# A change to a kernel

A Trainium2 kernel in raw Bass. Each change is traced through the code before it is run; then its result is given, and at the end why.

## The inputs

The reference program's inputs, by name, type and shape:

~~~text
L0_attn_x: float32 [16, 512, 256]
L0_attn_w_qkv: float32 [768, 256]
L0_attn_b_qkv: float32 [768]
L0_attn_w_proj: float32 [256, 256]
L0_attn_b_proj: float32 [256]
L0_attn_pos_independent: float32 [64, 2]
L0_ffn_kernel: bfloat16 [256, 256]
L0_ffn_input_scale: float32 [1]
L0_ffn_kernel_scale: float32 [1]
L0_ffn_bias: bfloat16 [256]
~~~

## The kernel

This version passes the check below. Parts that the changes do not touch are left out, as marked.

~~~python
import itertools
from contextlib import ExitStack
import numpy as np
import concourse.bass as bass
from concourse import mybir
P = 128
B, T, C = 16, 512, 256
H, HD = 16, 16
TT = T // P
CT = C // P
G = 4
HU = H // G
# ... lines 13 to 16 left out
SLOTS = 12
CHUNKS = 12
ROW = G * SLOTS
WJ = [T - P * j for j in range(TT)]
# ... lines 21 to 45 left out
KINDS = ("PV", "MT", "QK", "V", "FF", "PJ", "T")
ORDER = [(KINDS[kind], i) for _, kind, i in sorted((at, kind, i) for kind, ats in enumerate(
    (PV_AT, MT_AT, QK_AT, V_AT, FF_AT, PJ_AT, [T_AT, T_AT])) for i, at in enumerate(ats))]
assert len(ORDER) % 2 == 0
MISC_BANK = {job: n % 2 for n, job in enumerate(ORDER)}
MASKED = -1.0e30
LEAST = -3.0e38
Q_HI, K_HI = slice(0, 2), slice(0, 3, 2)
Q_LO, K_LO = 2, 1
# ... lines 55 to 65 left out
def due(jobs, g, k, lag=0):
    return [i for i, (jg, jk) in enumerate(jobs) if SLOTS * jg + jk == SLOTS * g + k - lag]
# ... lines 68 to 75 left out
def build(nc, x, w_qkv, b_qkv, w_proj, b_proj, pos, ffn_w, s_in, s_k, ffn_b, feat_q, feat_k, out):
    with ExitStack() as ctx:
# ... lines 78 to 81 left out
        def sem(name):
            return ctx.enter_context(nc.semaphore(name))
# ... lines 84 to 88 left out
        XH = sb("xnT_hi", [P, CT, T], F32R)
        XL = sb("xnT_lo", [P, CT, T], F32R)
        QKP = sb("qk_parts", [P, 2, ROWS, 2, T], F32R)
        VA = sb("v_ones", [P, TT, H, HD, 2], F32)
        VS = sb("v_rows", [P, TT, C], F32)
        OT = sb("out_T", [P, T], F32)
        AS = sb("attn", [P, 2, CT, T], F32)
        DEN = sb("denominators", [P, T // 8], F32)
        RDEN = sb("denominators_inv", [P, T // 8], F32)
        AH = sb("attn_hi", [P, CT, T], F32R)
        AL = sb("attn_lo", [P, CT, T], F32R)
        XB = sb("xnT_bf16", [P, CT, T], BF16)
        QZ = sb("quant_work", [P, 2, CT, T], F32)
        QT, QM = QZ[:, 0], QZ[:, 1]
        QE = XN[:, :, :].rearrange("p t c -> p (t c)").rearrange("p (a n) -> p a n", n=T)
        XQ = sb("xq", [P, CT, T], BF16)
# ... lines 105 to 114 left out
        WH = sb("w_qkvT_hi", [P, CT, 3 * C], F32R)
        WL = sb("w_qkvT_lo", [P, CT, 3 * C], F32R)
        PH = sb("w_projT_hi", [P, CT, C], F32R)
        PL = sb("w_projT_lo", [P, CT, C], F32R)
        KQ = sb("ffn_w_q", [P, CT, C], BF16)
        IDF = sb("ident_f32", [P, P], F32)
# ... lines 121 to 132 left out
        RB = QE
# ... lines 134 to 141 left out
        SB_ = [ps(f"score_{i}", [P, 512]) for i in "abc"]
        STB = [ps(f"scoreT_{i}", [P, 512]) for i in "abc"]
# ... lines 144 to 187 left out
        max_loaded = [sem(f"max{g}_in_stack") for g in range(G)]
        s_ready = sem("scores_in_psum")
        max_done = sem("chunk_max_done")
        mh_done = sem("max_hi_written")
        mt_ready = sem("max_T_in_psum")
        mts_ready = sem("max_T_written")
        st_ready = sem("scoresT_in_psum")
        exp_done = sem("exp_done")
        mask_done = sem("probs_masked")
        pv_done = sem("pv_done")
        ot_ready = sem("out_T_written")
        ot_stored = [sem(f"out_T{i}_regrouped") for i in range(2)]
        den_loaded = [sem(f"denominators{i}_regrouped") for i in range(2)]
# ... lines 201 to 207 stand in the diff
        v_ready = sem("v_in_psum")
        vs_ready = sem("v_rows_written")
        va_ready = sem("v_beside_ones")
        qt_done = sem("quant_t_done")
        qz_done = sem("quant_over_done")
        qk_magic = sem("quant_guard_done")
        qe_done = sem("quant_exponent_done")
        qm_done = sem("quant_magic_done")
        qr_done = sem("quant_rounded")
        xq_ready = sem("xq_ready")
        ff_ready = sem("ffn_in_psum")
        y1_ready = sem("y1_written")
        y2_ready = sem("y2_written")
        xp_ready = sem("x_plus_bias")
        xy_ready = sem("x_plus_ffn")
        pj_ready = sem("proj_in_psum")
        out_ready = sem("out_written")
        out_stored = sem("out_stored")
        def probs(g, j):
            if j == 0:
                o, w, at = HU * T * (g % 2), T, slice(0, T)
            elif j == 1:
                o, w, at = 2 * HU * T, WJ[1], slice(0, WJ[1])
            else:
                o, w, at = 2 * HU * T + HU * WJ[1], WJ[2] + WJ[3], slice(0, WJ[2]) if j == 2 else slice(WJ[2], WJ[2] + WJ[3])
            return PROBS[:, o:o + HU * w].rearrange("p (h n) -> p h n", h=HU)[:, :, at]
        def by_pairs(a):
            return a.rearrange("p (i j) -> p j i", j=4)
        def pair_rows(u):
            return slice(u % 4, P, 4)
        def head_rows(h):
            return slice(64 * (h % 2) + h // 2, 64 * (h % 2) + 64, 4)
        def qk_part(m, part):
            at = ((Q_HI, Q_LO), (K_HI, K_LO))[m % 2][part]
            return QKP[:, m // 2, at, m % 2, :]
# ... lines 243 to 249 left out
        def rows_of(h):
            return slice(64 * (h % 2), 64 * (h % 2) + 64), h // 2
        def max_rows(g, h):
            o, u = 64 * (h % 2), (HU * g + h) // 2
            if g < 2:
                return EXT[o + 32:o + 34, u, 0, :].bitcast(F32)
            return STK[o + 11:o + 16:4, u, 0, :].bitcast(F32)
        def send_max(eng, g, heads=range(HU)):
            for h in heads:
                eng.dma_start(max_rows(g, h), MTS[2 * TT * h:2 * TT * h + 2 * TT, g % 2, :].bitcast(F32)) \
                    .then_inc(max_loaded[g], 16)
        def wait_alone(eng, always, *pairs):
            held = [(s, v if isinstance(v, int) else eng.compute_val(v)) for s, v in pairs]
            eng.wait_ge(*always)
            for s, v in held:
                eng.wait_ge(s, v)
        def send_attn(eng, b, g):
# ... lines 267 to 272 stand in the diff
        def x_slot(b):
            return X[:, bass.ds(b % 4, 1), :, :].rearrange("p o t c -> p (o t) c")
        block = ctx.enter_context(nc.Block())
        @block.sync
        def _(sp):
            def load_x(b):
                sp.dma_start(x_slot(b), x[bass.ds(b, 1), :, :].rearrange("o (t p) c -> p (o t) c", p=P)) \
                    .then_inc(x_loaded, 16)
            def load_stack(b, g):
                for u in (2 * g, 2 * g + 1):
                    sp.dma_start(STK[:, u, :, :].bitcast(F32), QKP[pair_rows(u), u // 4, :, :, :].bitcast(F32)) \
                        .then_inc(stack_loaded[g], 16)
            def load_max(b, g):
                sp.wait_ge(mts_ready, 4 * b + g + 1)
                send_max(sp, g)
            def regroup(b, g, early):
                if g == 0 and not early:
                    wait_alone(sp, (w_loaded, 16), (al_ready, b), (rc_ready, b), (ot_ready, 4 * b + g + 1))
                else:
                    sp.wait_ge(ot_ready, 4 * b + g + 1)
                send_attn(sp, b, g)
            def store_recips(b):
                wait_alone(sp, (w_loaded, 16), (rc_ready, b + 1), (rb_loaded, 32 * (b + 1)))
                sp.dma_start(recips.rearrange("h (e j) -> (h e) j", e=8), RDEN[:, :]).then_inc(rc_stored, 16)
            def spread_recips(b, last):
                if not last:
                    wait_alone(sp, (w_loaded, 16), (rc_stored, 16 * (b + 1)), (t_ready, 2 * (b + 3)))
                else:
                    sp.wait_ge(rc_stored, 16 * (b + 1))
                    sp.wait_ge(qm_done, 2 * B)
# ... lines 303 to 321 stand in the diff
            load_x(0)
            sp.dma_start(w_raw[:, 0:4, :], w_qkv[0:2 * C, :].rearrange("(m p) c -> p m c", p=P)).then_inc(w_loaded, 16)
            sp.dma_start(w_raw[:, 4:6, :], w_qkv[2 * C:3 * C, :].rearrange("(m p) c -> p m c", p=P)) \
                .then_inc(wv_loaded, 16)
            sp.dma_start(BQ[:, 4:6], b_qkv[2 * C:3 * C].rearrange("(m p) -> p m", p=P),
                         allow_slow_non_contiguous=True).then_inc(small_loaded, 16)
            sp.dma_start(SC[:, 0:1], s_in.partition_broadcast(P)).then_inc(small_loaded, 16)
            sp.dma_start(SC[:, 1:2], s_k.partition_broadcast(P)).then_inc(small_loaded, 16)
            sp.dma_start(BP[:, :], b_proj.partition_broadcast(P)).then_inc(small_loaded, 16)
            sp.dma_start(BF[:, :], ffn_b.partition_broadcast(P)).then_inc(small_loaded, 16)
            sp.dma_start(wp_raw, w_proj.rearrange("(m p) c -> p m c", p=P)).then_inc(small_loaded, 16)
            sp.dma_start(kern_raw, ffn_w.rearrange("(m p) c -> p m c", p=P)).then_inc(small_loaded, 16)
            sp.wait_ge(x_loaded, 16)
# ... lines 335 to 345 left out
            for u, loaded in enumerate((first_pair, stack_loaded[0])):
# ... lines 347 to 353 left out
            def store_out(b):
                sp.wait_ge(out_ready, 2 * (b + 1))
                sp.dma_start(out[bass.ds(b - 1, 1), :, :].rearrange("o (t p) c -> p (o t) c", p=P),
                             x_slot(b + 3)).then_inc(out_stored, 16)
            def body(b, first, last, load):
                if not first:
                    sp.wait_ge(st_ready, ROW * b)
# ... lines 361 to 367 left out
                if load:
                    if not first:
                        sp.wait_ge(out_stored, 16 * b)
# ... lines 371 to 374 left out
                if not last:
                    wait_alone(sp, (w_loaded, 16), (st_ready, ROW * b + SLOTS),
# ... lines 377 to 382 left out
                if not last:
                    wait_alone(sp, (w_loaded, 16), (st_ready, ROW * b + 2 * SLOTS))
                    load_stack(b + 1, 1)
                load_max(b, 3)
                regroup(b, 1, first)
                if not last:
                    wait_alone(sp, (w_loaded, 16), (st_ready, ROW * b + 3 * SLOTS),
                               (ql_ready, 4 * (b + 1) + 4))
                    load_stack(b + 1, 2)
                if not last:
                    load_max(b + 1, 0)
                regroup(b, 2, first)
                if not first and not last:
                    store_out(b)
            body(0, True, False, True)
            with sp.Fori(1, B - 2) as b:
# ... lines 399 to 414 stand in the diff
            bank_read = [None, None]
            def done(kind, i, b):
                return {"V": (vs_ready, 2 * b + i + 3), "T": (xl_ready, 2 * b + i + 5),
                        "QK": (ql_ready, 4 * b + i + 5), "FF": (y1_ready, 2 * b + i + 1),
                        "PV": (ot_ready, 4 * b + (i + 1) % G), "PJ": (out_ready, 2 * b + i + 1), "MT": (mts_ready, 4 * b + i + 2)}[kind]
            def misc(kind, i, b):
                n = MISC_BANK[kind, i]
                if bank_read[n]:
                    pe.wait_ge(*bank_read[n])
                bank_read[n] = done(kind, i, b)
                return MBS[n]
            def split3(o, a, b_, n):
                (ah, al), (bh, bl) = a, b_
                for ct in range(CT):
                    for i, (l, r) in enumerate(((ah, bh), (ah, bl), (al, bh))):
                        last = mm(o, l(ct), r(ct), start=(ct == 0 and i == 0), stop=(ct == CT - 1 and i == 2))
                return last
            def job_T(b, ct):
                if ct == 0:
                    pe.wait_ge(xn_ready, TT * (b + 1))
                bank = misc("T", ct, b - 2)
                for t in range(TT):
                    last = nc.tensor.transpose(bank[:, P * t:P * t + P], XN[:, t, P * ct:P * ct + P], IDF[:, :])
                last.then_inc(t_ready, 1)
            def job_QK(b, m):
# ... lines 440 to 442 left out
                bank = misc("QK", m, b - 1)
                split3(bank[:, :], (lambda ct: WH[:, ct, col:col + P], lambda ct: WL[:, ct, col:col + P]),
                       (lambda ct: XH[:, ct, :], lambda ct: XL[:, ct, :]), T).then_inc(qk_ready, 1)
            def by_tokens(bank, i, ah, al, bh, bl):
                for t in (2 * i, 2 * i + 1):
                    o = bank[:, C * (t % 2):C * (t % 2) + C]
# ... lines 449 to 451 left out
            def job_V(b, i):
                by_tokens(misc("V", i, b - 1), i, XH, XL, lambda ct: WH[:, ct, 2 * C:3 * C], lambda ct: WL[:, ct, 2 * C:3 * C]) \
                    .then_inc(v_ready, 1)
            def job_PJ(b, i):
                if i == 0:
                    pe.wait_ge(al_ready, b + 2)
                by_tokens(misc("PJ", i, b + 1), i, AH, AL, lambda ct: PH[:, ct, :], lambda ct: PL[:, ct, :]).then_inc(pj_ready, 1)
            def job_FF(b, i):
# ... lines 460 to 462 left out
                bank = misc("FF", i, b)
                for t in (2 * i, 2 * i + 1):
                    for ct in range(CT):
                        last = mm(bank[:, C * (t % 2):C * (t % 2) + C], XQ[:, ct, P * t:P * t + P], KQ[:, ct, :],
                                  start=(ct == 0), stop=(ct == CT - 1))
                last.then_inc(ff_ready, 1)
            def job_MT(b, g):
                pe.wait_ge(mh_done, 4 * b + g + 1)
                bank = misc("MT", (g - 1) % G, b if g else b - 1)
                for part, ident in enumerate((IDF, NID)):
                    last = mm(bank[0:HU * 2 * TT, 0:P], MX[:, g % 2, 32 * part:32 * part + 32], ident[:, :],
                              start=(part == 0), stop=(part == 1))
                last.then_inc(mt_ready, 1)
            def scores(b, g, c, n=None):
                early = n is not None
                n = CHUNKS * g + c if n is None else n
                rows, u = rows_of(HU * g + (c % 4 ^ 1))
                if c == 0 and not early:
                    pe.wait_ge(stack_loaded[g], 32 * (b + 1))
                if n >= 3 or not early:
                    pe.wait_ge(max_done, ROW * b + n - 2)
                o = 0
                for qt in QUERY_TILES[c]:
                    w = P * (qt + 1)
                    last = mm(SB_[n % 3][:, o:o + w], STK[rows, u, 0, P * qt:P * qt + P], STK[rows, u, 1, 0:w],
# ... lines 488 to 492 left out
            def scores_T(b, g, k, first):
                n = SLOTS * g + k
                rows, u = rows_of(HU * g + k % 4)
                if k == 0:
                    if isinstance(b, int) and b == 0 and g < 2:
                        pe.wait_ge(feat_loaded[g], 64)
                    pe.wait_ge(max_loaded[g], 64 * (b + 1))
                if n >= 3 or not first:
                    pe.wait_ge(exp_done, ROW * b + n - 2)
                tiles = [k // 4] if k < 8 else [2, 3]
                o = 0
                for j in tiles:
                    bank = STB[n % 3][:, o:o + WJ[j]]
                    o += WJ[j]
                    last = mm(bank, STK[rows, u, 1, P * j:P * j + P], STK[rows, u, 0, P * j:T], start=True, stop=(g >= 2))
                    if g < 2:
                        yield
                        last = mm(bank, EXT[rows, u, 1, P * j:P * j + P], EXT[rows, u, 0, P * j:T],
# ... lines 511 to 514 left out
            def in_turn(*streams):
                streams = list(streams)
                while streams:
                    streams = [x for x in streams if next(x, streams) is not streams]
            def pv(b, g, tiles, then):
# ... lines 520 to 525 left out
                bank = misc_of("PV", g)
                for j in tiles:
                    pe.wait_ge(mask_done, 12 * b + 3 * g + min(j, 2) + 1)
                    for i in range(HU):
                        last = mm(bank[32 * i:32 * i + 32, P * j:T],
# ... lines 531 to 538 left out
            pe.sem_inc(pj_ready, 2)
            def warm(n, bank):
                for _ in range(n):
                    mm(bank[:, :], CMQ[:, 0:P], CMQ[:, :], start=True, stop=True)
            pe.wait_ge(ident_steps, 5)
            warm(8, SB_[0])
            pe.wait_ge(w_loaded, 16)
            for ct in range(CT):
                for m in range(4):
                    last = nc.tensor.transpose(by_pairs(SB_[ct][:, P * m:P * m + P]), w_raw[:, m, P * ct:P * ct + P], IDF[:, :])
                last.then_inc(setup_T, 1)
            warm(7, STB[2])
            banks = [misc("T", ct, -2) for ct in range(CT)]
            for t in range(TT):
                pe.wait_ge(xn_ready, t + 1)
                for ct in range(CT):
                    last = nc.tensor.transpose(banks[ct][:, P * t:P * t + P], XN[:, t, P * ct:P * ct + P], IDF[:, :])
# ... lines 556 to 559 left out
            mm(STB[1][:, 0:2], HEAD[:, :], POS[:, 0:1].broadcast_to([P, 2]), start=True, stop=True).then_inc(csum_ready, 1)
            warm(4, STB[2])
# ... lines 562 to 566 left out
            for ct in range(CT):
                for m in range(2):
                    last = nc.tensor.transpose(SB_[2][:, C * ct + P * m:C * ct + P * m + P],
                                               w_raw[:, 4 + m, P * ct:P * ct + P], IDF[:, :])
# ... lines 571 to 573 left out
            for ct in range(CT):
                for m in range(2):
                    last = nc.tensor.transpose(STB[ct][:, P * m:P * m + P], wp_raw[:, m, P * ct:P * ct + P], IDF[:, :])
# ... lines 577 to 581 left out
            def project_bias():
                for ct in range(CT):
                    for i, w in enumerate((PH, PL)):
                        last = mm(STB[0][:, 0:C], BQ[:, 4 + ct:5 + ct].broadcast_to([P, P]), w[:, ct, :].bitcast(F32),
                                  start=(ct == 0 and i == 0), stop=(ct == CT - 1 and i == 1))
                last.then_inc(bp_ready, 1)
            pe.wait_ge(first_pair, 16)
            for n, c in enumerate(FIRST_CHUNKS):
# ... lines 590 to 596 left out
                else:
                    warm(1, STB[2])
            pe.wait_ge(ident_steps, 8)
            job_MT(0, 0)
            for c in range(CHUNKS):
                in_turn(scores(0, 1, c))
                if c == 2:
                    for ct in range(CT):
                        job_T(1, ct)
                else:
                    warm(1, STB[2])
            pe.wait_ge(consts_made, 4)
            pe.wait_ge(bp_made, 1)
            def body(b, first, last, more):
                if not first and not last:
                    for n in range(2):
                        job = [x for x in ORDER if MISC_BANK[x] == n][-1]
                        bank_read[n] = done(*job, b - 1)
                for g in range(G):
                    nb, ng = (b, g + 2) if g < 2 else (b + 1, g - 2)
                    ahead = not (last and g >= 2)
                    for k in range(SLOTS):
                        pb, pg = (b, g - 1) if g else (b - 1, 3)
# ... lines 620 to 626 stand in the diff
                                pv(pb, pg, range(1) if pg in PV_REST_AT else range(TT), None if pg in PV_REST_AT else then)
                            if pg in PV_REST_AT and (g, k) == PV_REST_AT[pg]:
                                pv(pb, pg, range(1, TT), then)
                        if first and (g, k) == FIRST_MT_AT:
                            job_MT(b, 1)
                        if not last:
                            for i in due(QK_AT, g, k):
                                job_QK(b + 1, i)
                            for i in due(V_AT, g, k):
                                job_V(b + 1, i)
                        for i in due(FF_AT, g, k):
                            job_FF(b, i)
                        if not first:
                            for i in due(PJ_AT, g, k):
                                job_PJ(b - 1, i)
                        if (g, k) == T_AT and more:
                            for i in range(CT):
                                job_T(b + 2, i)
            body(0, True, False, True)
            with pe.Fori(1, B - 2) as b:
                body(b, False, False, True)
            body(B - 2, False, False, False)
            body(B - 1, False, True, False)
# ... lines 650 to 669 stand in the diff
            act.dma_start(fq_raw, feat_q).then_inc(feat_raw, 16)
            act.dma_start(fk_raw, feat_k).then_inc(feat_raw, 16)
            act.dma_start(POS[:, :], pos.rearrange("a b -> (a b)").rearrange("(p o) -> p o", o=1)) \
                .then_inc(feat_raw, 16)
            for m in range(4):
                act.dma_start(BQ[:, m:m + 1], b_qkv[P * m:P * m + P].rearrange("(j i) -> i j", j=4),
                              allow_slow_non_contiguous=True).then_inc(bq_loaded, 16)
            def V_evac(b, i):
                act.wait_ge(v_ready, 2 * b + i + 1)
                if i == 0 and not (isinstance(b, int) and b == 0):
                    act.wait_ge(va_ready, b)
                A(VS[:, 2 * i:2 * i + 2, :], misc_of("V", i)[:, :].rearrange("p (t c) -> p t c", c=C), ACT.Copy).then_inc(vs_ready, 1)
            def XH_evac(b, ct):
                act.wait_ge(t_ready, 2 * b + ct + 1)
                A(XH[:, ct, :], misc_of("T", ct)[:, :], ACT.Copy).then_inc(xh_ready, 1)
            def XB_evac(b, ct):
                A(XB[:, ct, :], misc_of("T", ct)[:, :], ACT.Copy).then_inc(xb_ready, 1)
            def QK_evac(b, m):
# ... lines 688 to 691 left out
                A(qk_part(m, 0), misc_of("QK", m)[:, :].unsqueeze(1).broadcast_to([P, 2, T]), ACT.Identity, bias=BQ[:, bias:bias + 1]).then_inc(qh_ready, 1)
            def max_hi(b, g):
                act.wait_ge(max_done, ROW * b + CHUNKS * (g + 1))
# ... lines 695 to 697 left out
                A(both.bitcast(F32R), whole.unsqueeze(1).broadcast_to([P, 2, HU, TT]), ACT.Copy).then_inc(mh_done, 1)
            def max_T(b, g):
                act.wait_ge(mt_ready, 4 * b + g + 1)
                A(MTS[:, g % 2, :], misc_of("MT", (g - 1) % G)[0:HU * 2 * TT, 0:P], ACT.Copy, scale=-1.0).then_inc(mts_ready, 1)
            def normalise(b, t):
                if t == 0:
                    act.wait_ge(t_ready, 2 * b)
                    if not (isinstance(b, int) and b == 1):
                        act.wait_ge(qm_done, 2 * b)
                wait_alone(act, (w_loaded, 16), (nmr_done, b + 1))
                A(XN[:, t, :], x_slot(b)[:, t, :], ACT.Identity, scale=RSTD[:, t:t + 1], bias=NMR[:, t:t + 1]) \
                    .then_inc(xn_ready, 1)
            for ct in range(CT):
                act.wait_ge(setup_T, ct + 1)
                A(WH[:, ct, 0:C], SB_[ct][:, 0:C], ACT.Copy, scale=HD ** -0.5)
                A(WH[:, ct, C:2 * C], SB_[ct][:, C:2 * C], ACT.Copy).then_inc(setup_hi, 1)
            act.wait_ge(bq_loaded, 64)
            A(BQ[:, 0:2], BQ[:, 0:2], ACT.Copy, scale=HD ** -0.5).then_inc(bq_scaled, 1)
            act.wait_ge(nmr_done, 1)
            for t in range(TT):
                A(XN[:, t, :], x_slot(0)[:, t, :], ACT.Identity, scale=RSTD[:, t:t + 1], bias=NMR[:, t:t + 1]) \
                    .then_inc(xn_ready, 1)
            for ct in range(CT):
                XH_evac(0, ct)
            act.wait_ge(csum_ready, 1)
            A(CSUM[:, :], STB[1][:, 0:2], ACT.Copy).then_inc(csum_copied, 1)
            for ct in range(CT):
# ... lines 725 to 727 left out
            def first_QK_evac(m):
                act.wait_ge(qk_ready, m + 1)
                bias = [0, 2, 1, 3][m]
                A(qk_part(m, 0)[:, 0, :], misc_of("QK", m)[:, :], ACT.Identity, bias=BQ[:, bias:bias + 1]).then_inc(qh_ready, 1)
                act.wait_ge(qh_ready, m + 1)
                A(qk_part(m, 0)[:, 1, :], qk_part(m, 0)[:, 0, :].bitcast(F32), ACT.Copy).then_inc(qc_ready, 1)
# ... lines 734 to 736 left out
            A(WH[:, :, 2 * C:3 * C], SB_[2][:, :].rearrange("p (a c) -> p a c", c=C), ACT.Copy).then_inc(setup_hi, 1)
            for ct in range(CT):
                act.wait_ge(setup_T, 4 + ct)
                A(PH[:, ct, :], STB[ct][:, 0:C], ACT.Copy).then_inc(setup_hi, 1)
# ... lines 741 to 746 left out
            max_hi(0, 0)
            max_T(0, 0)
            act.wait_ge(mts_ready, 1)
            send_max(act, 0, (2, 3))
            act.wait_ge(qz_done, 1)
            for ct in range(CT):
                XH_evac(1, ct)
                XB_evac(1, ct)
            act.wait_ge(kq_made, 1)
            def out_T(b, g, skip_wait):
                act.wait_ge(pv_done, 4 * b + g + 1)
                if not skip_wait:
                    before = (g - 1) % 2, 16 * (2 * b + (g + 1) // 2)
# ... lines 760 to 768 stand in the diff
                    act.wait_ge(pj_ready, 2 * (b + 1))
                A(AH[:, ct, :], attn_row(b)[:, ct, :], ACT.Copy).then_inc(ah_ready, 1)
            def body(b, first, last, more):
                for g in range(G):
                    for k in range(SLOTS):
                        pb, pg = (b, g - 1) if g else (b - 1, 3)
                        if (g, k) == FIRST_MAX_AT if first and g == 0 else k == MAX_AT:
                            if not (last and g == 3):
                                max_hi(*((b, g + 1) if g < 3 else (b + 1, 0)))
                        if k == OUT_AT and not (first and g == 0):
                            if g == 0:
                                out_T(pb, pg, False)
                            if not (last and g == 3):
# ... lines 782 to 784 left out
                        act.wait_ge(st_ready, ROW * b + SLOTS * g + k + 1)
# ... lines 786 to 789 left out
                        A(probs_slot(g, k), STB[(SLOTS * g + k) % 3][:, 0:w], ACT.Exp).then_inc(exp_done, 1)
# ... lines 791 to 804 left out
                                XB_evac(b + 2, i)
                        if not first:
                            for ct in due(AH_AT, g, k):
                                attn_hi(b - 1, ct)
                        for i in due(FF_OUT_AT, g, k):
                            act.wait_ge(ff_ready, 2 * b + i + 1)
                            if i == 0 and not last:
                                act.wait_ge(qz_done, b + 2)
                            A(Y1[:, 2 * i:2 * i + 2, :], misc_of("FF", i)[:, :].rearrange("p (t c) -> p t c", c=C),
                              ACT.Identity, scale=SC[:, 3:4]).then_inc(y1_ready, 1)
            body(0, True, False, True)
            with act.Fori(1, B - 2) as b:
                body(b, False, False, True)
# ... lines 818 to 827 stand in the diff
            def stats(b, t):
                if t == 0:
                    dve.wait_ge(x_loaded, 16 * (b + 1))
                V.bn_stats(ST6[:, t, :], x_slot(b)[:, t, :]).then_inc(bn_done, 1)
            def aggregate(b):
                if not (isinstance(b, int) and b == 0):
                    dve.wait_ge(ve_done, b)
                    dve.wait_ge(nm_done, b)
                for t in range(TT):
                    wait_alone(dve, (x_loaded, 16), (bn_done, 4 * b + t + 1))
                    V.bn_aggr(MV[:, t, :], ST6[:, t, :]).then_inc(mv_done, 1)
            def T_lo(b, ct):
                if isinstance(b, int) and b == 0:
# ... lines 841 to 843 left out
                V.tensor_tensor(XL[:, ct, :], misc_of("T", ct)[:, :], XH[:, ct, :].bitcast(F32), ALU.subtract) \
                    .then_inc(xl_ready, 1)
            def QK_lo(b, m):
                bias = [0, 2, 1, 3][m]
                dve.wait_ge(qh_ready, 4 * b + m + 1)
                V.scalar_tensor_tensor(out=qk_part(m, 1), in0=misc_of("QK", m)[:, :], scalar=BQ[:, bias:bias + 1],
                                       in1=qk_part(m, 0)[:, 0, :].bitcast(F32), op0=ALU.add, op1=ALU.subtract) \
                    .then_inc(ql_ready, 1)
            def chunk_max(b, g, c, n=None):
                n, h, o = CHUNKS * g + c if n is None else n, c % 4 ^ 1, 0
                wait_alone(dve, (x_loaded, 16), (s_ready, ROW * b + n + 1))
                for qt in QUERY_TILES[c]:
                    w = P * (qt + 1)
                    bank = SB_[n % 3][:, o:o + w]
                    o += w
                    last = V.tensor_tensor_reduce(bank, bank, CMQ[:, T - w:T], 1.0, LEAST, ALU.add, ALU.max,
                                                  MX[:, g % 2, 8 * h + 4 + qt:8 * h + 5 + qt])
                last.then_inc(max_done, 1)
            def invert(b):
                for i in range(2):
                    dve.wait_ge(den_loaded[i], 32 * (b + 1))
                V.reciprocal(RDEN[:, :], DEN[:, :]).then_inc(rc_ready, 1)
            def result(b, i):
                dve.wait_ge(pj_ready, 2 * b + i + 3)
                dve.wait_ge(xy_ready, b + 1)
                xs = x_slot(b + 4)[:, 2 * i:2 * i + 2, :]
                V.tensor_tensor(xs, misc_of("PJ", i)[:, :].rearrange("p (t c) -> p t c", c=C), xs, ALU.add) \
                    .then_inc(out_ready, 1)
            def quant_magic(b, part):
                exponents = QE0 if isinstance(b, int) and b == 0 else QE
                if part == 0:
                    if isinstance(b, int) and b < 2:
                        dve.wait_ge(qk_magic, b + 1)
                    else:
                        wait_alone(dve, (x_loaded, 16), (qk_magic, b + 1), (div_done, b - 1))
                    V.tensor_scalar(exponents.bitcast(I32), QT.bitcast(I32), 0x7F800000, None, ALU.bitwise_and) \
                        .then_inc(qe_done, 1)
                else:
                    dve.wait_ge(qe_done, b + 1)
                    ct = part - 1
                    V.scalar_tensor_tensor(out=QM[:, ct], in0=exponents[:, ct], scalar=E4_LEAST, in1=QM[:, ct],
                                           op0=ALU.max, op1=ALU.mult).then_inc(qm_done, 1)
# ... lines 886 to 890 left out
            dve.sem_inc(out_ready, 2)
            dve.wait_ge(ident_steps, 3)
            V.tensor_reduce(ROWC[:, :], IDF[:, :].rearrange("p (a d j) -> p d a j", d=HD, j=4)[:, 0:4, :, :], AX_XY, ALU.add) \
# ... lines 894 to 899 left out
            V.tensor_copy(q_hi, fq_raw)
            V.tensor_copy(k_hi, fk_raw).then_inc(feat_hi, 1)
            dve.wait_ge(feat_hi, 1)
            V.tensor_tensor(ext_raw[:, 1, 0, :], fq_raw, q_hi.bitcast(F32), ALU.subtract)
            V.tensor_tensor(ext_raw[:, 0, 1, :], fk_raw, k_hi.bitcast(F32), ALU.subtract)
            V.tensor_copy(ext_raw[:, 0, 0, :], q_hi.bitcast(F32))
            V.tensor_copy(ext_raw[:, 1, 1, :], k_hi.bitcast(F32)).then_inc(feat_parts, 1)
            for ct in range(CT):
                dve.wait_ge(setup_hi, ct + 1)
                V.scalar_tensor_tensor(out=WL[:, ct, 0:C], in0=SB_[ct][:, 0:C], scalar=HD ** -0.5,
                                       in1=WH[:, ct, 0:C].bitcast(F32), op0=ALU.mult, op1=ALU.subtract)
                V.tensor_tensor(WL[:, ct, C:2 * C], SB_[ct][:, C:2 * C], WH[:, ct, C:2 * C].bitcast(F32),
                                ALU.subtract).then_inc(setup_lo, 1)
            dve.wait_ge(small_loaded, 16 * 7)
            then(V.reciprocal(SC[:, 4:5], SC[:, 1:2]))
            then(V.reciprocal(SC[:, 2:3], SC[:, 0:1]))
            then(V.tensor_tensor(SC[:, 3:4], SC[:, 0:1], SC[:, 1:2], ALU.mult))
            for ct in range(CT):
# ... lines 918 to 924 left out
            V.tensor_tensor(WL[:, :, 2 * C:3 * C], SB_[2][:, :].rearrange("p (a c) -> p a c", c=C),
                            WH[:, :, 2 * C:3 * C].bitcast(F32), ALU.subtract).then_inc(setup_lo, 1)
            for ct in range(CT):
                dve.wait_ge(setup_hi, 4 + ct)
                V.tensor_tensor(PL[:, ct, :], STB[ct][:, 0:C], PH[:, ct, :].bitcast(F32), ALU.subtract) \
# ... lines 930 to 937 left out
            for n, c in enumerate(FIRST_CHUNKS):
                chunk_max(0, 0, c, n)
            dve.wait_ge(bp_ready, 1)
            V.tensor_tensor(BP[:, :], STB[0][:, 0:C], BP[:, :], ALU.add).then_inc(bp_made, 1)
            dve.wait_ge(kq_step, 3)
            V.tensor_scalar(ke.bitcast(I32), kt.bitcast(I32), 0x7F800000, None, ALU.bitwise_and).then_inc(kq_step, 1)
            dve.wait_ge(kq_step, 4)
            V.scalar_tensor_tensor(out=km, in0=ke, scalar=E4_LEAST, in1=km, op0=ALU.max, op1=ALU.mult) \
# ... lines 946 to 950 left out
            def body(b, first, last, more):
                for g in range(G):
                    nb, ng = (b, g + 2) if g < 2 else (b + 1, g - 2)
                    ahead = not (last and g >= 2)
                    for k in range(SLOTS):
# ... lines 956 to 968 left out
                        if last and (g, k) == LAST_INVERT_AT:
                            dve.wait_ge(den_loaded[0], 32 * B)
                            dve.wait_ge(den_loaded[1], 32 * B - 16)
                            V.reciprocal(RDEN[0:96, :], DEN[0:96, :]).then_inc(rc_ready, 1)
                        if more:
                            for t in due(STATS_AT, g, k):
                                stats(b + 2, t)
                            if (g, k) == AGGR_AT:
                                aggregate(b + 2)
                        if not last:
                            for part in due(MAGIC_AT, g, k):
                                quant_magic(b + 1, part)
            body(0, True, False, True)
            with dve.Fori(1, B - 2) as b:
                body(b, False, False, True)
# ... lines 984 to 1000 stand in the diff
                xs = x_slot(B - 1)[:, t, :]
                V.tensor_tensor(xs, [STB[0], STB[1], SB_[0], SB_[1]][t][:, 0:C], xs, ALU.add).then_inc(out_ready, 1)
        @block.gpsimd
        def _(pool):
            GP = nc.gpsimd
            def rstd(b):
                if isinstance(b, int) and b == 0:
                    pool.wait_ge(mv_done, 4)
                else:
                    wait_alone(pool, (ident_steps, 3), (mv_done, 4 * b + 4), (nmr_done, b))
                GP.tensor_scalar(VE[:, :], MV[:, :, 1], 1.0, EPS, ALU.mult, ALU.add).then_inc(ve_done, 1)
                pool.wait_ge(ve_done, b + 1)
                GP.tensor_tensor(RSTD[:, :], VE[:, :], NH[:, :], ALU.pow).then_inc(rstd_done, 1)
                GP.tensor_scalar(NM[:, :], MV[:, :, 0], -1.0, 0.0, ALU.mult, ALU.add).then_inc(nm_done, 1)
                pool.wait_ge(nm_done, b + 1)
                pool.wait_ge(rstd_done, b + 1)
                GP.tensor_tensor(NMR[:, :], NM[:, :], RSTD[:, :], ALU.mult).then_inc(nmr_done, 1)
            def quant_scale(b):
                if isinstance(b, int) and b == 0:
# ... lines 1020 to 1022 left out
                GP.tensor_scalar(QT, XB[:, :, :], SC[:, 2:3], 1.0, ALU.mult, ALU.mult).then_inc(qt_done, 1)
                GP.tensor_scalar(QM, XB[:, :, :], SC[:, 2:3], E4_OVER, ALU.mult, ALU.mult).then_inc(qz_done, 1)
                wait_alone(pool, (ident_steps, 3), (qz_done, b + 1))
                GP.tensor_scalar(QM, QM, 0.0, E4_MAGIC, ALU.mult, ALU.add).then_inc(qk_magic, 1)
# ... lines 1027 to 1029 left out
            def quant_write(b):
                pool.wait_ge(qr_done, b + 1)
                pool.wait_ge(ff_ready, 2 * b)
                GP.tensor_tensor(XQ[:, :, :], QT, QM, ALU.subtract).then_inc(xq_ready, 1)
            def mask(b, g, i):
                wait_alone(pool, (ident_steps, 3), (exp_done, ROW * b + SLOTS * g + LAST_SLOT[i] + 1))
# ... lines 1036 to 1040 left out
            def ffn_bias(b):
                pool.wait_ge(y1_ready, 2 * (b + 1))
                GP.tensor_tensor(Y1[:, :, :], Y1[:, :, :], BF[:, :].unsqueeze(1).broadcast_to([P, TT, C]),
                                 ALU.add).then_inc(y2_ready, 1)
            def add_ffn(b):
                pool.wait_ge(y2_ready, b + 1)
                pool.wait_ge(xp_ready, b + 1)
                xs = x_slot(b + 4)
                GP.tensor_tensor(xs, xs, Y1[:, :, :], ALU.add).then_inc(xy_ready, 1)
            def add_bias(b):
                pool.wait_ge(xn_ready, TT * (b + 1))
                pool.wait_ge(bp_made, 1)
                xs = x_slot(b)
                GP.tensor_tensor(xs, xs, BP[:, :].unsqueeze(1).broadcast_to([P, TT, C]), ALU.add) \
                    .then_inc(xp_ready, 1)
            def v_beside_ones(b, first):
# ... lines 1057 to 1060 left out
                GP.tensor_scalar(VA[:, :, :, :, 0].rearrange("p t h d -> p (t h d)"), VS[:, :, :].rearrange("p t c -> p (t c)"),
                                 1.0, 0.0, ALU.mult, ALU.add).then_inc(va_ready, 1)
            def divide(b):
                at = attn_row(b)
                wait_alone(pool, (ident_steps, 3), (rb_loaded, 32 * (b + 2)), (ot_stored[0], 32 * (b + 1)),
                           (ot_stored[1], 32 * (b + 1)))
                GP.tensor_tensor(at, at, RB, ALU.mult).then_inc(div_done, 1)
            def attn_parts(b):
                at = attn_row(b)
                wait_alone(pool, (ident_steps, 3), (ah_ready, 2 * (b + 1)))
                GP.tensor_tensor(AL[:, :, :], at, AH[:, :, :].bitcast(F32), ALU.subtract) \
                    .then_inc(al_ready, 1)
            def const_rows():
                def row(d, n):
                    return ROWC[:, d:d + 1].broadcast_to([P, n])
# ... lines 1076 to 1080 left out
                GP.tensor_tensor(CPART[:, 1, :], CSUM[:, :], row(0, 2), ALU.mult).then_inc(cpart_step, 1)
                GP.tensor_tensor(CPART[:, 2, :], CSUM[:, :], row(1, 2), ALU.mult).then_inc(cpart_step, 1)
                GP.tensor_tensor(CLO[:, :], CSUM[:, :], row(1, 2), ALU.mult).then_inc(cpart_step, 1)
                pool.wait_ge(cpart_step, 4)
                GP.tensor_tensor(CPART[:, 3, :], CPART[:, 2, :], CLO[:, :].bitcast(F32), ALU.subtract).then_inc(cpart_step, 1)
                GP.tensor_tensor(CPART[:, 4, :], CPART[:, 1, :], CPART[:, 0, :], ALU.add).then_inc(cpart_step, 1)
                pool.wait_ge(cpart_step, 6)
                GP.tensor_tensor(k, CPART[:, 3, 0:1].broadcast_to([P, T]), CPART[:, 4, 0:1].broadcast_to([P, T]), ALU.add) \
                    .then_inc(const_made, 1)
            pool.sem_inc(al_ready, 1)
            GP.memset(IDF[:, :], 0.0).then_inc(ident_steps, 1)
            pool.wait_ge(ident_steps, 1)
            GP.affine_select(out=IDF[:, :], in_=IDF[:, :], compare_op=ALU.not_equal, fill=1.0, base=0,
# ... lines 1094 to 1109 left out
            for step, (sign, base) in enumerate(((1, 0), (-1, HD - 1))):
                pool.wait_ge(head_made, step + 1)
                GP.affine_select(out=HEAD[:, :], in_=HEAD[:, :], compare_op=ALU.is_ge, fill=0.0, base=base,
                                 pattern=[[-sign * HD, 2], [0, HD], [-sign * 2 * HD, 4]], channel_multiplier=sign).then_inc(head_made, 1)
# ... lines 1114 to 1120 left out
            GP.tensor_scalar(kt, kr, SC[:, 4:5], 1.0, ALU.mult, ALU.mult).then_inc(kq_step, 1)
            GP.tensor_scalar(km, kr, SC[:, 4:5], E4_OVER, ALU.mult, ALU.mult).then_inc(kq_step, 1)
            pool.wait_ge(kq_step, 2)
            GP.tensor_scalar(km, km, 0.0, E4_MAGIC, ALU.mult, ALU.add).then_inc(kq_step, 1)
# ... lines 1125 to 1127 left out
            GP.tensor_tensor(KQ[:, :, :].rearrange("p a c -> p (a c)"), kt, km, ALU.subtract).then_inc(kq_made, 1)
# ... lines 1129 to 1179 left out
~~~

## The check

Each version is built for the chip and then run in the instruction-level simulator with its race detector on. The run must end, and the outputs must be finite and agree with the reference within bounds. A version can fail by a data race, a semaphore race, a deadlock, NaN or inf, wrong values, a read of memory that it has not written, or a refusal by the build. The simulator fills memory that was never written with NaN and refuses most reads of bytes that still belong to an earlier tile.

## Change 1, to the kernel above

~~~diff
--- before.py
+++ after.py
@@ -201,7 +201,8 @@
         rc_ready = sem("denominators_inverted")
         rc_stored = sem("inverses_stored")
         rb_loaded = sem("inverses_spread")
-        rb_last = sem("last_inverses_spread")
+        ls_ready = sem("last_heads_in_place")
+        li_ready = sem("last_heads_inverted")
         div_done = sem("attn_divided")
         ah_ready = sem("attn_hi_written")
         al_ready = sem("attn_lo_written")
@@ -267,6 +268,10 @@
             r = 64 * (g % 2)
             eng.dma_start(attn_row(b)[r:r + HU * HD, g // 2, :], OT[0:P:2, :]).then_inc(ot_stored[g % 2], 16)
             eng.dma_start(DEN[32 * g:32 * g + 32, :], OT[1:P:2 * HD, :]).then_inc(den_loaded[g % 2], 16)
+        def store_last(eng, t):
+            eng.wait_ge(out_ready, 2 * B + t + 1)
+            eng.dma_start(out[B - 1:B, P * t:P * t + P, :].rearrange("o p c -> p (o c)"), x_slot(B - 1)[:, t, :]) \
+                .then_inc(out_stored, 16)
         recips = nc.dram_tensor("recips", (H, T), F32, kind="Internal").ap()
         def attn_row(b):
             return AS[:, bass.ds(b % 2, 1), :, :].rearrange("p o a n -> p (o a) n")
@@ -303,19 +308,15 @@
                 for ct in range(CT):
                     src = recips[8 * ct:8 * ct + 8, :].unsqueeze(1).broadcast_to([8, HD, T])
                     sp.dma_start(RB[:, ct, :], src).then_inc(rb_loaded, 16)
-            def store_recips_of(h0, h1, count):
-                sp.wait_ge(rc_ready, count)
+            def store_and_spread_last():
+                sp.wait_ge(rc_ready, B)
                 sp.wait_ge(rb_loaded, 32 * B)
-                sp.dma_start(recips[h0:h1, :].rearrange("h (e j) -> (h e) j", e=8), RDEN[8 * h0:8 * h1, :]) \
-                    .then_inc(rc_stored, 16)
-            def spread_recips_of(h0, h1, count, n):
-                sp.wait_ge(rc_stored, 16 * count)
+                sp.dma_start(recips[0:12, :].rearrange("h (e j) -> (h e) j", e=8), RDEN[0:96, :]).then_inc(rc_stored, 16)
+                sp.wait_ge(rc_stored, 16 * B)
                 sp.wait_ge(div_done, B - 1)
-                for lo in range(h0, h1, 8):
-                    hi = min(lo + 8, h1)
-                    r = HD * (lo % 8)
-                    sp.dma_start(RB[r:r + HD * (hi - lo), lo // 8, :],
-                                 recips[lo:hi, :].unsqueeze(1).broadcast_to([hi - lo, HD, T])).then_inc(n, 16)
+                for lo, hi in ((0, 8), (8, 12)):
+                    sp.dma_start(RB[0:HD * (hi - lo), lo // 8, :],
+                                 recips[lo:hi, :].unsqueeze(1).broadcast_to([hi - lo, HD, T])).then_inc(rb_loaded, 16)
             sp.sem_inc(out_stored, 16)
             sp.sem_inc(rb_loaded, 32)
             sp.sem_inc(stack_loaded[0], 16)
@@ -399,16 +400,11 @@
                 body(b, False, False, True)
             body(B - 2, False, False, False)
             body(B - 1, False, True, False)
-            store_recips_of(0, 12, B)
-            spread_recips_of(0, 12, B, rb_loaded)
-            store_recips_of(12, 16, B + 1)
-            spread_recips_of(12, 16, B + 1, rb_last)
+            store_and_spread_last()
             store_out(B - 1)
-            for i in range(2):
-                sp.wait_ge(out_ready, 2 * B + 2 * i + 2)
-                sp.dma_start(out[B - 1:B, 2 * P * i:2 * P * i + 2 * P, :].rearrange("o (t p) c -> p (o t) c", p=P),
-                             x_slot(B - 1)[:, 2 * i:2 * i + 2, :]).then_inc(out_stored, 16)
-            sp.wait_ge(out_stored, 16 * (B + 2))
+            for t in (0, 2):
+                store_last(sp, t)
+            sp.wait_ge(out_stored, 16 * (B + 4))
         @block.tensor
         def _(pe):
             mm = nc.tensor.matmul
@@ -620,7 +616,10 @@
                         if ahead:
                             in_turn(scores_T(b, g, k, first), scores(nb, ng, k))
                         else:
+                            if (g, k) == (2, 0):
+                                pe.wait_ge(max_done, ROW * B)
                             in_turn(scores_T(b, g, k, first))
+                            warm(1, SB_[0])
                         if not (first and g == 0):
                             then = None if last and g == 3 else (b, g + 1) if g < 3 else (b + 1, 0)
                             if (g, k) == PV_AT[pg]:
@@ -650,20 +649,20 @@
             pv(B - 1, 3, range(TT), None)
             banks = [STB[0], STB[1], SB_[0], SB_[1]]
             pe.wait_ge(exp_done, ROW * B)
-            pe.wait_ge(al_ready, B + 1)
-            for t in range(TT):
-                rows = slice(P * t, P * t + P)
-                mm(banks[t][:, 0:C], AH[:, 0, rows], PH[:, 0, :], start=True, stop=False)
-                mm(banks[t][:, 0:C], AH[:, 0, rows], PL[:, 0, :], start=False, stop=False)
-                mm(banks[t][:, 0:C], AL[:, 0, rows], PH[:, 0, :], start=False, stop=False)
-            pe.wait_ge(ah_ready, 2 * B)
-            for t in range(TT):
-                rows = slice(P * t, P * t + P)
-                mm(banks[t][:, 0:C], AH[:, 1, rows], PH[:, 1, :], start=False, stop=False)
-                mm(banks[t][:, 0:C], AH[:, 1, rows], PL[:, 1, :], start=False, stop=False)
-            pe.wait_ge(al_ready, B + 2)
-            for t in range(TT):
-                mm(banks[t][:, 0:C], AL[:, 1, P * t:P * t + P], PH[:, 1, :], start=False, stop=True).then_inc(pj_ready, 1)
+            pe.wait_ge(ot_ready, 4 * B)
+            for bank, a in ((SB_[2], 1), (STB[2], 0)):
+                mm(bank[64:P, :], IDF[:, a:P:2], OT[:, :], start=True, stop=True).then_inc(ls_ready, 1)
+            def last_PJ(rows, ct, a, w, start, stop):
+                for t in range(TT):
+                    last = mm(banks[t][:, 0:C], a[rows, ct, P * t:P * t + P], w[rows, ct, :], start=start, stop=stop)
+                    if stop:
+                        last.then_inc(pj_ready, 1)
+            for n, (rows, ct) in enumerate(((slice(0, P), 0), (slice(0, 64), 1), (slice(64, P), 1))):
+                pe.wait_ge(ah_ready, 2 * B - 1 + n)
+                last_PJ(rows, ct, AH, PH, n == 0, False)
+                last_PJ(rows, ct, AH, PL, False, False)
+                pe.wait_ge(al_ready, B + 1 + n)
+                last_PJ(rows, ct, AL, PH, False, n == 2)
         @block.scalar
         def _(act):
             A = nc.scalar.activation
@@ -760,9 +759,6 @@
                     act.wait_ge(ot_stored[before[0]], before[1])
                     act.wait_ge(den_loaded[before[0]], before[1])
                 A(OT[:, :], misc_of("PV", g)[:, :], ACT.Copy).then_inc(ot_ready, 1)
-                if g == 3 and isinstance(b, int) and b == B - 1:
-                    act.wait_ge(ot_ready, 4 * B)
-                    send_attn(act, b, 3)
             def attn_hi(b, ct):
                 if ct == 0:
                     act.wait_ge(div_done, b + 1)
@@ -818,10 +814,12 @@
             body(B - 2, False, False, False)
             body(B - 1, False, True, False)
             out_T(B - 1, 3, False)
-            for ct in range(CT):
-                act.wait_ge(div_done, B + ct)
-                act.wait_ge(pj_ready, 2 * B)
-                A(AH[:, ct, :], attn_row(B - 1)[:, ct, :], ACT.Copy).then_inc(ah_ready, 1)
+            act.wait_ge(pj_ready, 2 * B)
+            for n, (rows, ct) in enumerate(((slice(0, P), 0), (slice(0, 64), 1), (slice(64, P), 1))):
+                act.wait_ge(div_done, B + n)
+                A(AH[rows, ct, :], attn_row(B - 1)[rows, ct, :], ACT.Copy).then_inc(ah_ready, 1)
+            for t in (1, 3):
+                store_last(act, t)
         @block.vector
         def _(dve):
             V = nc.vector
@@ -984,17 +982,23 @@
             body(B - 2, False, False, False)
             body(B - 1, False, True, False)
             at = attn_row(B - 1)
-            dve.wait_ge(den_loaded[1], 32 * B)
-            V.reciprocal(RDEN[96:P, :], DEN[96:P, :]).then_inc(rc_ready, 1)
-            for ct in range(CT):
-                dve.wait_ge(rb_loaded, 32 * (B + 1))
-                dve.wait_ge(ot_stored[0], 32 * B)
-                dve.wait_ge(ot_stored[1], 32 * B)
-                if ct == 1:
-                    dve.wait_ge(rb_last, 16)
-                V.tensor_tensor(at[:, ct, :], at[:, ct, :], RB[:, ct, :], ALU.mult).then_inc(div_done, 1)
-                dve.wait_ge(ah_ready, 2 * (B - 1) + ct + 1)
-                V.tensor_tensor(AL[:, ct, :], at[:, ct, :], AH[:, ct, :].bitcast(F32), ALU.subtract).then_inc(al_ready, 1)
+            def last_lo(n, rows, ct):
+                dve.wait_ge(ah_ready, 2 * B - 1 + n)
+                V.tensor_tensor(AL[rows, ct, :], at[rows, ct, :], AH[rows, ct, :].bitcast(F32), ALU.subtract).then_inc(al_ready, 1)
+            first_half, last_half = slice(0, 64), slice(64, P)
+            dve.wait_ge(rb_loaded, 32 * (B + 1))
+            dve.wait_ge(ot_stored[0], 32 * B)
+            dve.wait_ge(ot_stored[1], 32 * B - 16)
+            V.tensor_tensor(at[:, 0, :], at[:, 0, :], RB[:, 0, :], ALU.mult).then_inc(div_done, 1)
+            V.tensor_tensor(at[first_half, 1, :], at[first_half, 1, :], RB[first_half, 1, :], ALU.mult).then_inc(div_done, 1)
+            last_lo(0, slice(0, P), 0)
+            dve.wait_ge(ls_ready, 1)
+            V.reciprocal(RB[last_half, 1, :], SB_[2][last_half, :]).then_inc(li_ready, 1)
+            last_lo(1, first_half, 1)
+            dve.wait_ge(ls_ready, 2)
+            dve.wait_ge(li_ready, 1)
+            V.tensor_tensor(at[last_half, 1, :], STB[2][last_half, :], RB[last_half, 1, :], ALU.mult).then_inc(div_done, 1)
+            last_lo(2, last_half, 1)
             dve.wait_ge(xy_ready, B)
             for t in range(TT):
                 dve.wait_ge(pj_ready, 2 * B + t + 1)
~~~

### Trace

1. Hunks in order.
   - Semaphores: `rb_last` goes; `ls_ready` and `li_ready` come.
   - `store_last(eng, t)` is new: a [128, 256] store from `x_slot(B - 1)[:, t, :]`, +16 on `out_stored`.
   - SP: the two-part store/spread of reciprocals becomes `store_and_spread_last` for heads 0..11 only. The tail stores t = 0, 2 and waits `16 * (B + 4)`.
   - PE body: at (2, 0) of the last batch it waits `max_done`, then runs `warm(1, SB_[0])` per slot.
   - PE tail: two identity matmuls into `SB_[2]` and `STB[2]` rows 64..127, then `last_PJ` in three row pieces.
   - ACT: `send_attn(act, b, 3)` goes; `AH` is written in three pieces; t = 1, 3 are stored.
   - DVE tail: multiplies and low parts in three pieces, with a reciprocal from PSUM into `RB[64:128, 1]`.

2. Does the identity matmul yield what the removed DMAs gave? `pv` writes 32 rows per head, from `VA[..., HD, 2]`, so even rows of `OT` hold values and odd rows hold that head's denominator, once per d. With `IDF[:, 1:P:2]` (64 columns), row 64+m gets `OT[1+2m]`. With a = 0 it gets `OT[2m]`. The old `attn_row(b)[64:128, 1, :]` took `OT[0:P:2, :]`, the same rows. Denominators arrive already repeated 16 times per head, as the spread did. Shapes: lhsT [128, 64], rhs [128, 512], out [64, 512] fp32, one full bank. All of `OT` is written by `A(OT[:, :], ...)`, so no zero meets an unwritten NaN there.

3. Are the two banks free then? `STB[2]`: PE waits `exp_done, ROW * B`, so every exp is finished. `SB_[2]`: PE waited `max_done, ROW * B` = 768, which is 48 chunks for each of 16 batches, so all of DVE's work on the score banks is over. `OT` is ready by `ot_ready, 4 * B`, reached by ACT's `out_T(B - 1, 3, False)`. That waits `pv_done` 64, `ot_stored[0]` and `den_loaded[0]` 16 * (30 + 2) = 512, supplied by SP's regroup of g = 2. No cycle: PE issues `pv(B - 1, 3, ...)` first.

4. Can the new `max_done` wait at (2, 0) hang? The last scores, (B-1, 3, 11), are issued at slot (1, 11) since `nb, ng = (b, g + 2)` for g < 2. DVE's slot body carries the same `nb, ng, ahead`, so the last maximum appears to be taken at about that slot. Its exact lines are left out. The printed `max_hi(b, g + 1)` of ACT wants the same value for g = 3 during g = 2, so the passing code already needs it soon. Nothing printed makes DVE depend on PE work past (2, 0). `warm` then writes `SB_[0]` with no DVE reader left, and later use as `banks[2]` is on PE too, with `start=True` on its first matmul.

5. Counts without the g = 3 send. `ot_stored[1]` and `den_loaded[1]` now end at 32B - 16 = 496. DVE waits `32 * B - 16`; the last invert already used 496. Pool's `divide(b)` runs for b up to B-2 and wants at most 480. No remaining printed wait asks 512 on index 1.

6. SP values. `rc_ready`: 15 inverts plus the 96-row one give B = 16. `rb_loaded`: 32 seeded + 32 * 15 = 512 = 32B, then two DMAs give 544 = 32(B+1). `rc_stored` reaches 16B with the single store. The spread writes `RB[0:128, 0]` and `RB[0:64, 1]`. `div_done, B - 1` is waited before overwriting `RB`.

7. Is DVE's write to `RB[64:128, 1]` a race with pool's last divide or the old spread, `RB` being the `XN` bytes? DVE first waits `rb_loaded, 32 * (B + 1)`. Those DMAs were issued after SP saw `div_done` B-1 and `rb_loaded` 32B. Order holds through SP, and the new spread touches other partitions.

8. `at[64:128, 1]` is now written by DVE rather than a DMA. The former users of that slot are batch B-3 (same b % 2). SP's g = 0 regroup waits `(al_ready, b)` = B-1, which with the seed of 1 is `attn_parts(B-3)`; that one waited for ACT's high part. DVE waits `ot_stored[0], 32 * B`, after that DMA, so it is ordered. Operands: one PSUM input (`STB[2]`) and one SBUF input, all starting at partition 64. The Trainium skill's PSUM page allows VectorE one PSUM tensor input, and this obeys it. The DVE-to-DVE read of `RB` is closed by `dve.wait_ge(li_ready, 1)`, needed here because the DRAIN after every DVE op does not make same-engine reads safe.

9. Run the tail. `div_done` 15, then DVE gives 16, 17; ACT waits 16 + n. `ah_ready` 30, then 31, 32, 33; PE and DVE wait 31 + n. `al_ready` 1 + 15 = 16, then 17, 18, 19; PE waits 17 + n. DVE order: two multiplies, `last_lo(0)`, reciprocal on `ls_ready` 1, `last_lo(1)`, third multiply on `ls_ready` 2, `last_lo(2)`. ACT's third copy waits 18, which DVE gives before `last_lo(2)` waits 33. PE issued the `ls_ready` matmuls before any `ah_ready` wait. No cycle appears. Each `last_lo` read of `at` follows DVE's own write through ACT's `div_done` wait.

10. May ACT overwrite `AH` while projection B-2 still reads? `act.wait_ge(pj_ready, 2 * B)`: 2 seeded + 2 * 15 = 32, so no. DVE's first `AL` write follows through `ah_ready` 31.

11. `last_PJ` sums: full rows ct 0, rows 0..63 and 64..127 of ct 1, each with three products; `start` only in the first set, `stop` only in the last. K = 64 pieces at partitions 0 and 64 match the row tiles of `rows_of`. Could two row tiles meet in one bank? The skill's tiling rule forbids simultaneous row tiles in a bank. At the join, row tile 0 runs t = 0..3 and then row tile 64 starts with t = 0. Three matmuls on other banks, and a wait on `ah_ready`, separate the two writes to `banks[0]`; matmuls start and complete in program order. `PL` and `PH` are sliced likewise.

12. Output. `out_ready` is 2 + 30 = 32, then 33..36; `store_last` waits 33 + t. `rearrange("o p c -> p (o c)")` folds a size-1 axis whose stride is not contiguous with c; the removed half-store likewise folded size-1 `o` over a slice. Shapes [128, 256] match. `out_stored`: 16 seeded + 16 * 15, then four stores: 16 * 20 = `16 * (B + 4)`, the exact total, so mixed queues do no harm. DVE reads each projection bank only after its own `pj_ready` step.

13. Weighing: the riskiest new accesses are DVE's PSUM reads of `SB_[2]`/`STB[2]`, closed by `ls_ready` and PE's `max_done` and `exp_done` waits, and the write over `RB[64:128, 1]`, closed by `rb_loaded, 32 * (B + 1)`. All counts agree and no cycle is seen. The residual doubt is the unseen DVE slot body behind the (2, 0) wait. The forecast is a pass.

Verdict before the run: it passes the check (chance of passing: 83 in 100).

### Result

The version failed with a data race.

~~~text
PsumBankConflict: PSUM bank conflict (core 0): PE WRITE(scoreT_a) and the earlier PE WRITE(scoreT_a) both use PSUM bank 3, partitions 0-31, and nothing orders them: the earlier instruction is PE instruction #5203 and engine PE is only synchronized with PE instructions through #5182. PSUM collision: two Tensor Engine matmuls from different row tiles (stationary operands at SBUF partitions 0 and 64, tiling mode 64x128) write the same PSUM bank quadrant (partitions 0-127 and 0-127) without ordering. The PE array runs different row tiles of one tiling mode concurrently; on trn2 this is NRT error 1004 (PSUM_COLLISION) at 4 or more fp32 columns per matmul and silently wrong sums at 1-2 columns.
Prior Instruction I-2648 :  PE Matmult wait:S[attn_lo_written]>=18 out=[dt.float32@scoreT_a_set:[[512, 128], [1, 256]]] in=[dt.float32r@w_projT_hi_set+256:[[512, 64], [1, 256]], dt.float32r@attn_lo_set+512:[[1024, 64], [1, 128]]] start_tensor_calc=False stop_tensor_calc=False tile_size=(64, 128) tile_position=(0, 0) 
Current Instruction I-2653 :  PE Matmult wait:S[attn_hi_written]>=33 out=[dt.float32@scoreT_a_set:[[512, 128], [1, 256]]] in=[dt.float32r@w_projT_hi_set+33024:[[512, 64], [1, 256]], dt.float32r@attn_hi_set+66048:[[1024, 64], [1, 128]]] start_tensor_calc=False stop_tensor_calc=False tile_size=(64, 128) tile_position=(64, 0) 
~~~

## Trying a fix

The message names two PE writes to scoreT_a, that is `banks[0]` or `STB[0]`. The earlier is the t = 0 matmul of `last_PJ(rows, ct, AL, PH, False, n == 2)` at n = 1, row tile 0. The later is the first `AH` matmul at n = 2, row tile 64. The change's `slice(0, 64)` and `slice(64, P)` pieces set it off. Step 11 took three intervening matmuls and program order as enough, but different row tiles run concurrently. The `ah_ready` 33 wait leads back through ACT and DVE to the identity matmuls, not to the n = 1 products, which fits "through #5182". A repair can make PE wait for completion of the n = 1 set. An increment on its last matmul covers all four banks and keeps the split; a semaphore of its own disturbs no count.

~~~diff
--- before.py
+++ after.py
@@ -204,4 +204,5 @@
         ls_ready = sem("last_heads_in_place")
         li_ready = sem("last_heads_inverted")
+        lh_ready = sem("last_first_half_projected")
         div_done = sem("attn_divided")
         ah_ready = sem("attn_hi_written")
@@ -658,4 +659,5 @@
                     if stop:
                         last.then_inc(pj_ready, 1)
+                return last
             for n, (rows, ct) in enumerate(((slice(0, P), 0), (slice(0, 64), 1), (slice(64, P), 1))):
                 pe.wait_ge(ah_ready, 2 * B - 1 + n)
@@ -663,5 +665,8 @@
                 last_PJ(rows, ct, AH, PL, False, False)
                 pe.wait_ge(al_ready, B + 1 + n)
-                last_PJ(rows, ct, AL, PH, False, n == 2)
+                last = last_PJ(rows, ct, AL, PH, False, n == 2)
+                if n == 1:
+                    last.then_inc(lh_ready, 1)
+                    pe.wait_ge(lh_ready, 1)
         @block.scalar
         def _(act):
~~~

PE now starts row tile 64 only after the last row-tile-0 matmul has completed, and matmuls complete in program order, so every bank is covered. The signal comes from an instruction already issued, so the wait adds no cycle. One more semaphore is a small risk for the total. Later DVE reads of the banks and the split final stores have not necessarily been exercised, but their printed counts agree, so a pass is likely. Chance of passing: 88 in 100.

The patched version passed the check.

The run confirms that the new wait removes the conflict and that the later tail still agrees with the reference; the patched version was not run on a chip. The patch cures the fault. One increment on the last n = 1 matmul serves, because matmuls complete in program order. It gives up the overlap between the n = 1 `AL` products and the first n = 2 products, and keeps the row split. No other printed place needs mending.

## Why change 1 failed

The Trainium skill's PSUM page decides the case: different row tiles may not access one PSUM bank at the same time, and software must order them. Before the change every matmul of the last projection contracted over all 128 partitions, so there was one row tile and no such pair.

The page measured error 1004 at four or more columns per matmul; these have 256. An overlap on a chip would be that error; no chip run shows whether these two do overlap.

The trace in hindsight. Step 11 went wrong. It asked the right question, about two row tiles in one bank, then closed it with "Three matmuls on other banks, and a wait on `ah_ready`, separate the two writes to `banks[0]`; matmuls start and complete in program order." Step 9 had walked the chain of that wait for counts, and it leads to `div_done` and `ls_ready`, not to a first-half matmul. Intervening matmuls are distance, not a wait. Program-order completion makes one increment on the last matmul of a set enough, but it does not replace the wait: the rule that the step itself cited asks for synchronization by software. In `last_PJ` the `.then_inc` appears only under `if stop`, so the n = 1 matmuls increment nothing that PE could wait on.

Step 13 called the `SB_[2]`/`STB[2]` reads and the write over `RB[64:128, 1]` riskiest, so the verdict rested on the wrong place. The counts of steps 9 and 12 for `ah_ready`, `al_ready` and `out_stored` stand. Step 7's "the new spread touches other partitions" is false as worded: the spread of channel half 0 covers all 128 partitions, and it is the other half of the free dimension that keeps it off `RB[64:128, 1]`. Its conclusion holds.

To carry over. When a change lets matmuls of different row tiles of one tiling mode write the same PSUM bank and quadrant, find, before the second tile's matmuls, an explicit drain of PE or a wait that is ordered after the completion of the first tile's, either through an increment on those or a later matmul or through another engine that waited for one. Queue order does not serve, nor does a wait whose chain does not lead back to them.
